# A change to a kernel

A Trainium2 kernel in raw Bass. Each change is traced through the code before it is run; then its result is given, and at the end why.

## The inputs

From the reference program:

~~~python
kernel_name = 'mk_flamingo_gated_d4_seqx_r8_c74a87'
~~~

The reference program's inputs, by name, type and shape:

~~~text
x: float32 [16, 128, 256]
ctx_2048: float32 [16, 128, 256]
mask_BxS2_bk0: bool [16, 128]
g_xattn: float32 [4]
g_ffn: float32 [4]
L0_xattn_decay: float32 []
L0_xattn_W_in: float32 [256, 256]
L0_xattn_b_in: float32 [256]
L0_xattn_W_out: float32 [256, 256]
L0_xattn_b_out: float32 [256]
L0_xattn_gamma: float32 [256]
L0_xattn_beta: float32 [256]
L0_ffn_weight: float32 [256, 256]
L0_ffn_scale_weight: float32 [256]
L0_ffn_bias: float32 [256]
L1_ffn_router_w: float32 [16, 256]
L1_ffn_w_gate: float32 [16, 256, 176]
L1_ffn_w_up: float32 [16, 256, 176]
L1_ffn_w_down: float32 [16, 176, 256]
L1_ffn_sh_gate: float32 [256, 704]
L1_ffn_sh_up: float32 [256, 704]
L1_ffn_sh_down: float32 [704, 256]
L1_ffn_sh_gate_w: float32 [256, 1]
L2_xattn_Wq: float32 [256, 256]
L2_xattn_Wk: float32 [256, 256]
L2_xattn_Wv: float32 [256, 256]
L2_ffn_wa: float32 [256, 16]
L2_ffn_rg: float32 [16, 256, 128]
L2_ffn_rgb: float32 [16, 128]
L2_ffn_rw1: float32 [16, 256, 128]
L2_ffn_rb1: float32 [16, 128]
L2_ffn_rw2: float32 [16, 128, 256]
L2_ffn_rb2: float32 [16, 256]
L2_ffn_sg: float32 [2, 256, 128]
L2_ffn_sgb: float32 [2, 128]
L2_ffn_sw1: float32 [2, 256, 128]
L2_ffn_sb1: float32 [2, 128]
L2_ffn_sw2: float32 [2, 128, 256]
L2_ffn_sb2: float32 [2, 256]
L3_xattn_gamma: float32 []
L3_ffn_gate_weight: float32 [16, 256]
L3_ffn_expert_bias: float32 [16]
L3_ffn_gate_proj: float32 [16, 128, 256]
L3_ffn_up_proj: float32 [16, 128, 256]
L3_ffn_down_proj: float32 [16, 256, 128]
L3_ffn_shared_gate: float32 [128, 256]
L3_ffn_shared_up: float32 [128, 256]
L3_ffn_shared_down: float32 [256, 128]
~~~

## The kernel

This version passes the check below. Parts that the changes do not touch are left out, as marked.

~~~python
import itertools
from contextlib import ExitStack
import concourse.bass as bass
from concourse import mybir
F32 = mybir.dt.float32
BF16 = mybir.dt.bfloat16
I32 = mybir.dt.int32
U8 = mybir.dt.uint8
ALU = mybir.AluOpType
ACT = mybir.ActivationFunctionType
AX = mybir.AxisListType
ds = bass.ds
P = 128
NB = 16
D = 256
C = D // P
NE = 16
W = D + 8
# ... lines 19 to 26 left out
PACKED = (("g_xattn", 4), ("g_ffn", 4), ("decay", 1), ("l0_bin", C), ("l0_gamma", D), ("l0_beta", D),
# ... lines 28 to 31 left out
class Chain:
    def __init__(self, eng, sem, base=0):
        self.eng, self.sem, self.base, self.n = eng, sem, base, 0
    def __call__(self, ins):
        ins.then_inc(self.sem, 1)
        self.n += 1
        self.eng.wait_ge(self.sem, self.base + self.n)
        return ins
def flat(ap):
    return ap.rearrange("p a b -> p (a b)")
class At:
    def __init__(self, k, j=None, steps=NB // 2 - 1):
        self.k, self.j, self.steps = k, j, steps
        self.u = k % 2
    def count(self, each, plus=0):
        if self.j is None:
            return self.k * each + plus
        return self.j * (2 * each) + (self.k * each + plus)
# ... lines 50 to 71 left out
def each_batch_far(eng, body):
    steps = NB // 2 - 2
# ... lines 74 to 83 left out
def _build(nc, io, top):
# ... lines 85 to 87 left out
    bank = [top.enter_context(nc.psum_tensor(f"bank{i}", [P, 512], F32)) for i in range(8)]
    x = sb("x", [P, NB, D])
    xn_wide = sb("xn_wide", [P, NB, W])
# ... lines 91 to 95 left out
    ones = sb("ones", [P, P])
    neg_half = sb("neg_half", [P, 64])
    stats = sb("stats", [P, NB, 6])
    var = sb("var", [P, 2, NB])
# ... lines 100 to 102 left out
    rstd = sb("rstd", [P, NB])
# ... lines 104 to 106 left out
    xs_wide = sb("xs_wide", [P, 2, W])
    xs = xs_wide[:, :, 0:D]
# ... lines 109 to 115 left out
    gbias = sb("gbias", [P, NE * 256], BF16)
# ... lines 117 to 130 left out
    slots_in, slots_out, bias_rows = io["slots_in"], io["slots_out"], io["bias_rows"]
    tg_x = sb("tg_x", [P, 4])
    tg_f = sb("tg_f", [P, 4])
    ZEROS = NE
    FIRST, LAST = 7, 12
    MIDDLE = 7
    ctxT_loaded, pack_loaded, late_loaded, rest_loaded = (
        top.enter_context(nc.semaphore(n)) for n in ("ctxT_loaded", "pack_loaded", "late_loaded", "rest_loaded"))
# ... lines 139 to 151 stand in the diff
        m = MOE[layer]
        n = m["E"] * C * 2 * m["I"]
        kp = m["I"] // m["parts"]
        gu = weights[:, 0:n].rearrange("p (e c i) -> p e c i", e=m["E"], c=C)
        routed_end = n + NE * m["parts"] * D
# ... lines 157 to 164 left out
    def kv_uses(home, end):
        return 16 * sum(kv_home[n] == home for n in range(end))
    def kv_place(home):
        return (row_space[:, 4 * D:6 * D], row_space[:, 6 * D:8 * D], flat(small["l0_win"]), flat(small["l0_wout"]),
                flat(small["l0_w"]))[home]
# ... lines 170 to 174 left out
    def kv_store(act, out, n):
# ... lines 176 to 181 left out
        act.dma_start(io["kv"][:, n, :], kv_place(home)).then_inc(kv_stored[home], 16)
    def load_experts(eng, layer):
        gu, dn, _, _, shared_dn = moe_views(layer)
        eng.dma_start(gu.rearrange("p e c i -> p (e c i)"), io[f"l{layer}_gu"]).then_inc(moe_loaded[layer - 1], 16)
        eng.dma_start(dn, io[f"l{layer}_dn"]).then_inc(moe_loaded[layer - 1], 16)
        eng.dma_start(shared_dn, io[f"l{layer}_sdn"]).then_inc(moe_loaded[layer - 1], 16)
    def carver(layer=None):
        names = [k for k, _ in PACKED]
        begin, end = (sum(n for _, n in PACKED[:names.index(k)]) for k in ("l0_gamma", "l1_router"))
        space, at, limit = (pack, [begin], end) if layer == 1 else (weights, [18 * (C * 2 * 128 + D)], WEIGHTS)
# ... lines 192 to 204 left out
    def pack_span(first, last):
        names = [k for k, _ in PACKED]
        begin, end = (sum(n for _, n in PACKED[:names.index(k) + i]) for i, k in enumerate((first, last)))
        return pack[:, begin:end]
    w_kv = pack_span("l2_wk", "l2_wv").rearrange("p (s c d) -> p s c d", s=2, c=C)
    def setup_and_decay(measure, root, stats_ready, rooted, zeroed):
        with ExitStack() as st:
            sem = lambda n: nc.alloc_semaphore(f"l0a_{n}")
            x_in = [sem(f"x_in{i}") for i in range(4)]
            ctx_in = [sem(f"ctx_in{i}") for i in range(4)]
            (cleared, gates_ready, own, cw_ready, based, beta_added, sums_done, sumT_ready, in_done, inT_ready,
             s_done, s_copied, spread, summed, g_ready, x_ready, w_ready, xs_cleared) = (
                sem(n) for n in ("cleared", "gates", "own", "cw", "based", "beta", "sums", "sumT", "in", "inT",
# ... lines 218 to 232 left out
            first = sum(n for _, n in PACKED[:[k for k, _ in PACKED].index("l0_scale")])
            quarter = lambda i: slice(4 * i, 4 * i + 4)
            w = small["l0_w"]
            block = st.enter_context(nc.Block())
            @block.sync
            def _(sp):
                for i in range(4):
                    sp.dma_start(x[:, quarter(i)], io["x"][:, quarter(i)]).then_inc(x_in[i], 16)
                for i in range(4):
                    sp.dma_start(ctx[:, quarter(i)], io["ctx"][:, quarter(i)]).then_inc(ctx_in[i], 16)
# ... lines 243 to 249 stand in the diff
                act.dma_start(pack[:, first:], io["pack"][:, first:]).then_inc(late_loaded, 16)
                act.dma_start(small["mask"][:], io["mask"]).then_inc(rest_loaded, 16)
                act.dma_start(small["l2_b2"][:], io["l2_b2"]).then_inc(rest_loaded, 16)
                act.wait_ge(pack_loaded, 16)
                nc.scalar.activation(K[:], small["decay"], ACT.Exp, scale=-1.0).then_inc(gates_ready, 1)
# ... lines 255 to 265 left out
            def _(pool):
                nc.gpsimd.memset(ident[:], 0.0).then_inc(cleared, 1)
                nc.gpsimd.memset(ones[:], 1.0).then_inc(cleared, 1)
                nc.gpsimd.memset(neg_half[:], -0.5).then_inc(cleared, 1)
                pool.iota(numbers_i[:], pattern=[[1, ROUTED]], base=0, channel_multiplier=0).then_inc(cleared, 1)
                pool.iota(lanes_i[:], pattern=[[0, 4]], base=1, channel_multiplier=1).then_inc(cleared, 1)
                pool.iota(base_i[:], pattern=[[NB * P, NE]], base=1, channel_multiplier=0).then_inc(cleared, 1)
                pool.iota(token_i[:], pattern=[[4 * P, NB], [1, 4]], base=-int(FAR), channel_multiplier=4
                          ).then_inc(cleared, 1)
                pool.iota(spare_i[:], pattern=[[P, 8]], base=4 * NB * P - int(FAR), channel_multiplier=1
                          ).then_inc(cleared, 1)
                pool.wait_ge(cleared, 8)
                nc.gpsimd.affine_select(out=ident[:], in_=ident[:], compare_op=ALU.not_equal, fill=1.0, base=0,
                                        pattern=[[-1, P]], channel_multiplier=1).then_inc(cleared, 1)
                nc.gpsimd.memset(xs_wide[:], 0.0).then_inc(xs_cleared, 1)
# ... lines 281 to 303 left out
            def _(dve):
# ... lines 305 to 315 left out
                dve.wait_ge(cleared, 9)
# ... lines 317 to 320 left out
                dve.sem_inc(cw_ready, 1)
# ... lines 322 to 366 left out
                for b in range(NB):
# ... lines 368 to 370 left out
                    nc.vector.scalar_tensor_tensor(x[:, b, :], xn[:, b, :], rstd[:, b:b + 1], x[:, b, :], ALU.mult,
# ... lines 372 to 376 left out
            def _(pe):
                pe.wait_ge(cw_ready, 1)
                nc.tensor.matmul(bank[0][:, 32:33], ones[:], cw[:, 0:1], start=True, stop=True)
# ... lines 380 to 397 left out
                nc.tensor.matmul(bank[1][0:NB, D:2 * D], ones[0:1, 0:NB], small["l0_bout"][0:1, :], start=False,
                                 stop=True).then_inc(s_done, 1)
                pe.wait_ge(s_copied, 1)
                for b in range(NB):
                    if b >= 4:
                        pe.wait_ge(summed, b - 3)
                    nc.tensor.matmul(bank[2 + b % 4][:, 0:D], ident[0:NB, b:b + 1].broadcast_to([NB, P]), summary,
# ... lines 405 to 411 left out
    def linear(measure, root, stats_ready, rooted, kept, blocked):
        with ExitStack() as st:
            sem = lambda n: nc.alloc_semaphore(f"l0f_{n}")
            normed, turned, xT_ready, y_ready, biased, added, own = (
                sem(n) for n in ("normed", "turned", "xT", "y", "biased", "added", "own"))
            block = st.enter_context(nc.Block())
# ... lines 418 to 424 stand in the diff
            def _(pool):
                for b in range(NB):
                    pool.wait_ge(normed, b + 1)
                    nc.gpsimd.tensor_tensor(x[:, b, :], x[:, b, :], small["l0_bias"], ALU.add).then_inc(biased, 1)
# ... lines 429 to 436 left out
            def _(pe):
                def turn(b):
                    pe.wait_ge(normed, b + 1)
                    if b >= 2:
                        pe.wait_ge(xT_ready, b - 1)
# ... lines 442 to 445 left out
                for b in range(NB):
                    if b + 1 < NB:
                        turn(b + 1)
                    pe.wait_ge(xT_ready, b + 1)
# ... lines 450 to 458 left out
            def _(act):
                def norm(b):
                    nc.scalar.activation(xn[:, b, :], x[:, b, :], ACT.Identity, bias=offset[:, b:b + 1],
                                         scale=rstd[:, b:b + 1]).then_inc(normed, 1)
                for b in range(3):
                    norm(b)
                for b in range(NB):
# ... lines 466 to 468 left out
                    nc.scalar.copy(flat(xT[:, b % 2]), XT[b % 2][:, 0:D]).then_inc(xT_ready, 1)
# ... lines 470 to 491 left out
    def masked_attention(measure, root, stats_ready, rooted, kept, blocked):
        carve = carver(1)
        with ExitStack() as st:
            sem = lambda n: nc.alloc_semaphore(f"l1a_{n}")
            (normed, turned, xT_ready, s_ready, m_ready, shift_ready, exp_ready, e_turned, eT_ready, y_ready, own,
# ... lines 497 to 504 left out
            bias_raw = carve([P, NE * 2])
            bias_part = [carve([P, NE]).bitcast(BF16) for _ in range(3)]
            b_in, b_parted, b_own, b_out, b_back = (sem(n) for n in ("b_in", "b_part", "b_own", "b_out", "b_back"))
            block = st.enter_context(nc.Block())
            XT, S, ET, Y = bank[0:2], bank[2:4], bank[4:6], bank[6:8]
            def there(b):
# ... lines 511 to 530 stand in the diff
                    if i < 2:
                        pool.wait_ge(b_parted, i + 1)
                        step(nc.gpsimd.tensor_tensor(bias_raw, bias_raw, bias_part[i], ALU.subtract))
                nc.gpsimd.memset(gbias[:], 0.0).then_inc(b_parted, 1)
                nc.gpsimd.memset(three_ones[:], 0.0).then_inc(b_parted, 1)
# ... lines 536 to 544 stand in the diff
                def turn(b):
                    pe.wait_ge(normed, b + 1)
                    if b >= 2:
                        pe.wait_ge(xT_ready, b - 1)
                    for c in range(C):
                        last = nc.tensor.transpose(XT[b % 2][:, c * P:(c + 1) * P], xn[:, b, c * P:(c + 1) * P], ident[:])
                    last.then_inc(turned, 1)
                def scores(b):
                    pe.wait_ge(xT_ready, b + 1)
# ... lines 554 to 583 left out
            def _(act):
                def norm(b):
                    nc.scalar.activation(xn[:, b, :], x[:, b, :], ACT.Identity, bias=offset[:, b:b + 1],
                                         scale=rstd[:, b:b + 1]).then_inc(normed, 1)
                def copy_x(b):
# ... lines 589 to 591 left out
                    nc.scalar.copy(flat(xT[:, b % 2]), XT[b % 2][:, 0:D]).then_inc(xT_ready, 1)
# ... lines 593 to 658 left out
    def many_heads(tiles, scattered):
        H, HD, G, W, N = 32, 8, 4, 32, 8
        ROOT_SCALE = 8192.0
        carve = carver()
        with ExitStack() as st:
# ... lines 664 to 674 stand in the diff
            of_token = slots_out[0:NB * P * 4].rearrange("(t p i) d -> p t i d", p=P, i=4)
            sq = flat(small["l0_win"])
            qk = small["l0_wout"]
            pvT = flat(small["l0_w"])
            mean = [carve([P, 2 * H]) for _ in range(2)]
# ... lines 680 to 684 left out
            v = [carve([P, C, G * 4, W]) for _ in range(2)]
# ... lines 686 to 695 left out
            per_token = lambda a: a.rearrange("p (t e) -> p t e", t=NB)
            rt = dict(rep=per_token(spare[:, 0:NB * PAD]), row=spare[:, NB * PAD:(PAD + 2) * NB].rearrange(
                "p (i t) -> p i t", i=2), prob=per_token(spare2[:, 0:NB * PAD]), before=spare2[:, NB * PAD:NB * PAD + P],
                sel=carve([P, NB, NE]), acc=carve([P, NE * MIDDLE]), go_on=carve([P, NE * MIDDLE]), tiles=tiles,
                lg=second_logits)
# ... lines 701 to 707 stand in the diff
            place = lambda c: slice(2 * HD * c, 2 * HD * c + HD)
            iterations = range(-6, NB + 3)
            def there(b):
                return 0 <= b < NB
            @block.sync
            def _(sp):
                for b in range(NB):
                    if b >= 2:
                        sp.wait_ge(row_added, 4 * (b - 1))
                    sp.dma_start(rows[:, b % 2], of_token[:, b]).then_inc(ready[b % 2], 16)
                    for n in ((), (0, 1), ())[b] if b < 3 else (b - 1,):
                        if n < KV_HEADS.start:
                            sp.dma_start(kv[:, n], io["kv"][:, n, :].rearrange("p (s d) -> p s d", s=2)
                                         ).then_inc(kv_in[n % 4], 16)
                gu, dn, _, _, shared_dn = moe_views(2)
                gu, each = flat(gu.rearrange("p e c i -> p e (c i)")), C * 2 * MOE[2]["I"]
                sp.dma_start(gu[:, NB * each:], io["l2_gu"][:, NB * each:]).then_inc(moe_loaded[1], 16)
                sp.dma_start(shared_dn, io["l2_sdn"]).then_inc(moe_loaded[1], 16)
                sp.dma_start(dn, io["l2_dn"]).then_inc(moe_loaded[1], 16)
                for t0, t1 in ((0, 12), (12, NB)):
                    sp.wait_ge(scaled, 2 * t1)
                    sp.wait_ge(v_ready, C * t1)
                    sp.dma_start(gu[:, t0 * each:t1 * each], io["l2_gu"][:, t0 * each:t1 * each]
                                 ).then_inc(moe_loaded[1], 16)
            @block.gpsimd
            def _(pool):
                nc.gpsimd.memset(rowmask[:], 1.0).then_inc(mask_ready, 1)
                for i in range(2):
                    nc.gpsimd.memset(v[i][:], 0.0).then_inc(mask_ready, 1)
                pool.wait_ge(mask_ready, 3)
                for i in range(2):
                    for c in range(C):
                        nc.gpsimd.memset(v[i][:, c, :, 2 * HD * c + HD], 1.0).then_inc(mask_ready, 1)
                pool.wait_ge(mask_ready, 7)
                for g in range(G):
                    rm = rowmask[32 * g:32 * g + 32]
                    nc.gpsimd.affine_select(out=rm, in_=rm, compare_op=ALU.is_ge, fill=0.0, base=0,
                                            pattern=[[-HD, 4]], channel_multiplier=1).then_inc(mask_ready, 1)
                pool.wait_ge(mask_ready, 11)
                for g in range(G):
                    rm = rowmask[32 * g:32 * g + 32]
                    nc.gpsimd.affine_select(out=rm, in_=rm, compare_op=ALU.is_ge, fill=0.0, base=HD - 1,
                                            pattern=[[HD, 4]], channel_multiplier=-1).then_inc(mask_ready, 1)
                pool.wait_ge(mask_ready, 15)
                make_before(pool, rt, tri_ready)
                step = Chain(pool, pool_own)
                def scatter(t, i):
                    if (t, i) == (0, 0):
                        pool.wait_ge(placed, 2)
                    pool.indirect_dma_start(out=slots_in, in_=xn_wide[:, t, :], in_offset=None,
# ... lines 758 to 760 left out
                def rstds(b):
                    pool.wait_ge(var_ready, b + 5)
                    nc.gpsimd.tensor_tensor(rr[:, b % 2, :], vv[:, b % 2, :], neg_half[:, 0:2],
                                            ALU.pow).then_inc(rstd_ready, 1)
# ... lines 765 to 788 left out
            def _(pe):
                def small_results_taken(b):
                    if there(b - 3):
                        pe.wait_ge(l_ready, b - 2)
                    else:
                        pe.wait_ge(xT_ready, b + 4)
                    if b == count_in:
                        pe.wait_ge(cnt_copied, 1)
# ... lines 797 to 812 left out
                def values(b, c):
# ... lines 814 to 818 left out
                    for g in range(G):
                        for j in range(4):
                            last = nc.tensor.matmul(PV[W * j:W * j + W, g * P:(g + 1) * P],
                                                    v[b % 2][:, c, 4 * g + j, :], e[:, G * c + g, j, :],
                                                    start=(c == 0 and g == 0), stop=(c == C - 1),
                                                    skip_group_check=True, tile_position=(0, W * j))
                    last.then_inc(pv_done, 1)
                def turn_qk(b):
# ... lines 827 to 829 left out
                    else:
                        pe.wait_ge(xT_ready, 2)
# ... lines 832 to 841 left out
                def turn_x(b):
# ... lines 843 to 846 left out
                    elif b == -2:
                        pe.wait_ge(xT_ready, 1)
# ... lines 849 to 851 left out
                            last = nc.tensor.transpose(T[:, c * P:(c + 1) * P], xs[:, (b + 3) % 2, c * P:(c + 1) * P],
                                                       ident[:])
                    if there(b - 3):
                        pe.wait_ge(r_normed, b - 2)
                        for c in range(C):
# ... lines 857 to 864 stand in the diff
                        pe.wait_ge(sel_ready, 1)
# ... lines 866 to 872 stand in the diff
                    last.then_inc(lg_ready, 1)
                def project(b):
                    pe.wait_ge(xT_ready, b + 1)
                    if b >= 2:
# ... lines 877 to 880 left out
                for b in iterations:
# ... lines 882 to 889 left out
                    if there(b):
                        scores(b, 1)
                    if there(b + 3) or there(b - 3):
                        turn_x(b)
# ... lines 894 to 902 stand in the diff
                    act.wait_ge(s_ready, N * b + G * c + g + 1)
                    if g == 0 and b:
                        act.wait_ge(pv_done, C * (b - 1) + c + 1)
                    nc.scalar.activation(e[:, G * c + g].rearrange("p j q -> p (j q)"), S[g][:], ACT.Exp,
# ... lines 907 to 912 left out
                def copy_x(b):
# ... lines 914 to 919 left out
                    nc.scalar.copy(xxT[:, half].rearrange("p i q -> p (i q)"),
                                   T[:, half.start * D:half.stop * D]).then_inc(xT_ready, 1)
                def copy_v(b):
# ... lines 923 to 929 left out
                    if there(b - 3):
                        act.wait_ge(lg_ready, b - 2)
                        nc.scalar.activation(second_logits[:, b - 3, :], T[:, D:D + NE], ACT.Exp, scale=-1.0
                                             ).then_inc(l_ready, 1)
# ... lines 934 to 941 left out
                for n in KV_HEADS:
                    act.wait_ge(kv_done, n + 1)
                    nc.scalar.copy(flat(kv[:, n]), S[n % 4][:]).then_inc(kv_copied, 1)
                act.wait_ge(mask_ready, 7)
                act.wait_ge(kv_copied, NB)
                for b in iterations:
# ... lines 948 to 958 stand in the diff
            @block.vector
            def _(dve):
                nc.vector.memset(mv[:], 1.0).then_inc(cleared, 1)
                nc.vector.memset(rt["prob"], FILL).then_inc(cleared, 1)
                nc.vector.memset(best[:], FILL).then_inc(cleared, 1)
                dve.wait_ge(cleared, 3)
                dve.wait_ge(mask_ready, 15)
                def add_row(b, i):
                    if i == 0:
                        dve.wait_ge(ready[b % 2], 16 * (b // 2 + 1))
                    else:
                        dve.wait_ge(row_added, 4 * b + i)
                    nc.vector.scalar_tensor_tensor(x[:, b, :], rows[:, b % 2, i, :], weight[:, b, i:i + 1],
                                                   x[:, b, :], ALU.mult, ALU.add).then_inc(row_added, 1)
                means = itertools.count(1)
                def moments(sides, at):
                    for _, b in sides:
                        nc.vector.bn_stats(stats[:, b, :], x[:, b, :]).then_inc(mean_ready, 1)
                    for side, b in sides:
                        dve.wait_ge(mean_ready, next(means))
                        nc.vector.bn_aggr(mv[:, at % 2, side, :], stats[:, b, :]).then_inc(mean_ready, 1)
                    dve.wait_ge(mean_ready, [next(means) for _ in sides][-1])
                    nc.vector.tensor_scalar(vv[:, at % 2, :], mv[:, at % 2, :, 1], LN_EPS, None, ALU.add
                                            ).then_inc(var_ready, 1)
# ... lines 983 to 987 left out
                def route_norm(b):
                    nc.vector.tensor_scalar(xn[:, b, :], x[:, b, :], mv[:, b % 2, 1, 0:1], rr[:, b % 2, 1:2],
                                            ALU.subtract, ALU.mult).then_inc(r_normed, 1)
                def squares_sum(b):
# ... lines 992 to 994 left out
                    nc.vector.tensor_reduce(mean[b % 2][:], sq.rearrange("p (h d) -> p h d", d=HD), AX.X,
                                            ALU.add).then_inc(own, 1)
                def mean_of_squares(b):
                    m = mean[b % 2]
                    dve.wait_ge(own, b + 1)
                    nc.vector.tensor_scalar(m[:], m[:], 1.0 / HD, 1e-6, ALU.mult, ALU.add).then_inc(sum_ready, 1)
                def scale(b, i):
# ... lines 1002 to 1006 left out
                    nc.vector.tensor_tensor(qk[:, i].rearrange("p (h d) -> p h d", h=H),
                                            raw.rearrange("p (h d) -> p h d", d=HD),
                                            rn[b % 2][:, i * H:(i + 1) * H].unsqueeze(2).broadcast_to([P, H, HD]),
                                            ALU.mult).then_inc(scaled, 1)
                def spread(b):
# ... lines 1012 to 1014 left out
                    nc.vector.tensor_tensor(qm[b % 2][:],
                                            T[:, 0:D].rearrange("p (c q) -> p c q", c=C).unsqueeze(2)
                                            .broadcast_to([P, C, 4, P]),
                                            rowmask[:].unsqueeze(1).unsqueeze(3).broadcast_to([P, C, 4, P]),
                                            ALU.mult).then_inc(q_spread, 1)
                    nc.vector.tensor_copy(flat(kT[b % 2]), T[:, D:2 * D]).then_inc(k_ready, 1)
# ... lines 1021 to 1024 left out
                def divide(b):
                    dve.wait_ge(i_ready, b + 1)
                    nc.vector.tensor_tensor(o[:].rearrange("p (c k) d -> p k c d", c=C),
                                            each[:, :, 0:HD].rearrange("p (k c) d -> p k c d", c=C),
                                            inv[:].rearrange("p (k c) -> p k c", c=C).unsqueeze(3)
                                            .broadcast_to([P, 4 * G, C, HD]), ALU.mult).then_inc(o_ready, 1)
                def finish(b):
                    dve.wait_ge(o_ready, b + 1)
                    nc.vector.scalar_tensor_tensor(x[:, b, :], flat(o), tg_x[:, 2:3], x[:, b, :], ALU.mult,
                                                   ALU.add).then_inc(added, 1)
                route_step = Chain(dve, route_own)
                def choosing():
                    dve.wait_ge(l_ready, MIDDLE)
# ... lines 1038 to 1055 stand in the diff
                    if there(b + 4):
                        norm(b + 4)
                    if there(b - 2):
# ... lines 1059 to 1065 stand in the diff
                        scale(b + 1, 0)
                    if there(b + 2):
# ... lines 1068 to 1086 stand in the diff
                        add_row(b + 5, 2)
                    if there(b - 1):
                        divide(b - 1)
                    if there(b + 5):
# ... lines 1091 to 1097 stand in the diff
                    if there(b + 5):
                        dve.wait_ge(row_added, 4 * (b + 6))
                        sides.append((0, b + 5))
                    if there(b - 1):
                        dve.wait_ge(added, b)
# ... lines 1103 to 1108 stand in the diff
        carve = carver()
        with ExitStack() as st:
            sem = lambda n: nc.alloc_semaphore(f"l3a_{n}")
            (factors, normed, k_ready, v_ready, s_ready, m_ready, m_turned, xm_ready, st_ready, e_ready, pv_done,
             pv_copied, o_turned, i_ready, o_ready, back, added, mask_ready, cleared, own, measured, var_ready,
             rooted, r_normed, r_turned, rx_ready, l_ready, l_taken, tri_ready, marked, sel_ready, counted, cnt_copied,
             route_own, placed, pool_own, padded, c_turned, c_copied, bias_ready, b_added, joined, scaled, summed, head_var, late_own,
             late_rooted) = (
                sem(n) for n in ("f", "normed", "k", "v", "s", "m", "mt", "xm", "st", "e", "pv", "pvc", "ot", "i", "o",
                                 "back", "added", "mk", "clr", "own", "meas", "rvar", "rooted", "rnormed", "rturned",
                                 "rx", "l", "ltaken", "tri", "marked", "sel", "counted", "cntc", "rown", "placed",
# ... lines 1120 to 1140 left out
            count_in = (11, 15)
            scatter_in = {12: 4, 13: 6, 14: 6, 15: 20}
# ... lines 1143 to 1149 left out
            block = st.enter_context(nc.Block(no_gpsimd_drain=True))
# ... lines 1151 to 1168 left out
            def scores_at(t):
                first = t + AHEAD
# ... lines 1171 to 1177 left out
            def steps():
                for t in range(-AHEAD, N * (NB + 2) + 2):
                    yield t, t // N, t % N
            def there(b):
                return 0 <= b < NB
# ... lines 1183 to 1190 left out
            def _(pool):
# ... lines 1192 to 1214 left out
                nc.gpsimd.memset(half[:], 1.0).then_inc(mask_ready, 1)
                nc.gpsimd.memset(minus[:], 0.0).then_inc(mask_ready, 1)
                for i in range(2):
                    nc.gpsimd.memset(v[i][:], 1.0).then_inc(mask_ready, 1)
                pool.wait_ge(mask_ready, 4)
                for g in range(G):
                    rows = slice(32 * g, 32 * g + 32)
                    nc.gpsimd.affine_select(out=half[rows], in_=half[rows], compare_op=ALU.is_ge, fill=0.0, base=0,
                                            pattern=[[-HD, 2]], channel_multiplier=1).then_inc(mask_ready, 1)
                    nc.gpsimd.affine_select(out=minus[rows], in_=minus[rows], compare_op=ALU.not_equal, fill=-1.0,
                                            base=-HD, pattern=[[HD, 2]], channel_multiplier=1).then_inc(mask_ready, 1)
                pool.wait_ge(mask_ready, 4 + 2 * G)
                for g in range(G):
                    rows = slice(32 * g, 32 * g + 32)
                    nc.gpsimd.affine_select(out=half[rows], in_=half[rows], compare_op=ALU.is_ge, fill=0.0,
                                            base=HD - 1, pattern=[[HD, 2]], channel_multiplier=-1
                                            ).then_inc(mask_ready, 1)
                pool.wait_ge(mask_ready, 4 + 3 * G)
# ... lines 1233 to 1254 left out
                def roots(r):
                    pool.wait_ge(var_ready, r + 1)
                    if r >= 2:
                        pool.wait_ge(r_normed, r - 1)
# ... lines 1259 to 1261 left out
                def scatter(t, i):
                    if i == 0 and t in (0, FIRST):
                        pool.wait_ge(placed, 2 if t == 0 else 4)
# ... lines 1265 to 1290 left out
            def _(pe):
                def logits_taken(b):
                    if there(b - 3):
                        pe.wait_ge(l_taken, b - 2)
                    if b in count_in:
                        pe.wait_ge(cnt_copied, count_in.index(b) + 1)
                def turn_routed(r):
                    pe.wait_ge(r_normed, r + 1)
# ... lines 1299 to 1301 left out
                def logits(r):
# ... lines 1303 to 1306 left out
                    last.then_inc(l_ready, 1)
                def count(g):
                    chosen = rt["sel"][:, slice(*groups[g])]
                    n = NE * (groups[g][1] - groups[g][0])
                    pe.wait_ge(tri_ready, 2)
                    pe.wait_ge(sel_ready, g + 1)
                    nc.tensor.matmul(T[:, L + NE:L + NE + n], rt["before"][:], flat(chosen), start=True, stop=True)
                    nc.tensor.matmul(T[:, L + NE + n:L + NE + 2 * n].rearrange("p (e t) -> p e t", e=NE), ones[:],
                                     chosen.rearrange("p t e -> p e t"), start=True, stop=True).then_inc(counted, 1)
# ... lines 1316 to 1717 left out
    def place_tokens(layer, dve, step, rt, t0, t1, counted, PRE, CNT, placed):
# ... lines 1719 to 1726 left out
        dve.wait_ge(*counted)
# ... lines 1728 to 1741 left out
        nc.vector.tensor_scalar(row_in[:, sl, 0:k], best[:, sl, 0:k], -1.0, None, ALU.add).then_inc(placed, 1)
        nc.vector.tensor_scalar(xn_wide[:, sl, D:D + 4], best[:, sl, 0:4], TAG * layer, None, ALU.add).then_inc(placed, 1)
        yield
    def rank_experts(layer, dve, step, rt):
        routed = shape_of(layer)[1]
        count, cum, spare = (rt["tiles"][:, i, :] for i in range(3))
# ... lines 1748 to 1792 left out
    def make_before(pool, rt, tri_ready):
        nc.gpsimd.memset(rt["before"][:], 1.0).then_inc(tri_ready, 1)
        pool.wait_ge(tri_ready, 1)
        nc.gpsimd.affine_select(out=rt["before"][:], in_=rt["before"][:], compare_op=ALU.is_gt, fill=0.0, base=0,
                                pattern=[[1, P]], channel_multiplier=-1).then_inc(tri_ready, 1)
    def mixture(layer, rt, carve, t0, scattered, late=0):
        m = MOE[layer]
        I, parts = m["I"], m["parts"]
# ... lines 1801 to 1808 left out
        with ExitStack() as st:
            sem = lambda n: nc.alloc_semaphore(f"m{layer}_{n}")
# ... lines 1811 to 1818 left out
            route_own, sel_ready, counted, tri_ready, placed, tiles_listed = (
                sem(n) for n in ("r_own", "sel", "counted", "tri", "placed", "tiles"))
            normed, f_turned, f_xT, l_ready, taken, to_act, act_done, marked = (
# ... lines 1822 to 1832 left out
            block = st.enter_context(nc.Block(no_gpsimd_drain=True))
# ... lines 1834 to 1861 left out
            class Tile:
# ... lines 1863 to 1866 left out
                def there(self):
                    return self.j is not None or 0 <= self.c < total
                def count(self, plus=1):
                    return self.c + plus if self.j is None else self.j * U + (self.c + plus)
# ... lines 1871 to 1880 left out
            def each_step(eng, step):
                for c in range(U):
                    step(Tile(c))
                with eng.Fori(0, turns) as j:
# ... lines 1885 to 1889 left out
            def _(pool):
                if layer < 3:
                    make_before(pool, rt, tri_ready)
# ... lines 1893 to 1895 left out
                if layer == 1:
                    pool.wait_ge(zeroed, 16 * ZEROS)
                for t in range(t0 - late // k, NB):
                    if t in [g[0] for g in groups]:
                        pool.wait_ge(placed, 2 * [g[0] for g in groups].index(t) + 2)
                    for i in range(k):
                        if layer < 3 and i % 2 == 0:
                            pool.wait_ge(sh_gated, send_from + ((t - t0) * k + i) // 2)
                        pool.indirect_dma_start(out=slots_in, in_=xn_wide[:, t, :], in_offset=None,
                                                out_offset=bass.IndirectOffsetOnAxis(ap=row_in[:, t, i:i + 1], axis=0)
                                                ).then_inc(scattered, 16)
                for n in range(total):
                    pool.wait_ge(y_copied, n + 3)
                    pool.wait_ge(places, n + 1)
                    pool.indirect_dma_start(out=slots_out, in_=y[:, n % U, :], in_offset=None,
                                            out_offset=bass.IndirectOffsetOnAxis(ap=y_rows[:, n % U:n % U + 1], axis=0)
# ... lines 1912 to 1919 stand in the diff
                    sp.reg_load(held, n.of(tile_block))
                    at = sp.snap(held, min_val=0, max_val=NE * NB - 1)
                    if n.j is not None:
                        sp.wait_ge(turned, n.count(1 - U))
                        sp.wait_ge(picked, n.count(1 - U))
# ... lines 1925 to 1933 left out
            def _(pe):
# ... lines 1935 to 1944 left out
                def logits(b):
# ... lines 1946 to 1951 left out
                    last.then_inc(l_ready, 1)
# ... lines 1953 to 2013 left out
                def count(g):
                    if layer < 3:
                        pe.wait_ge(tri_ready, 2)
                    pe.wait_ge(sel_ready, g + 1)
                    if g:
                        pe.wait_ge(placed, 2 * g)
                    chosen = rt["sel"][:, slice(*groups[g])]
                    nc.tensor.matmul(PRE[g].rearrange("p t e -> p (t e)"), rt["before"][:], flat(chosen), start=True,
                                     stop=True)
                    nc.tensor.matmul(CNT[g], ones[:], chosen.rearrange("p t e -> p e t"), start=True,
                                     stop=True).then_inc(counted, 1)
                turn_pair(0)
                for n in range(len(chunks) + 2):
# ... lines 2027 to 2044 left out
                    if n == list_at:
                        pe.wait_ge(ranked, 1)
                        nc.tensor.matmul(LIST, ones[0:NE, :], ranks_of(rt)[2], start=True, stop=True).then_inc(listed, 1)
# ... lines 2048 to 2064 left out
                def gate_up(n, e):
                    out = GU[n.c % 2][:, 0:2 * I]
                    pe.wait_ge(xT_ready, n.count())
# ... lines 2068 to 2073 left out
                def turn_h(n):
                    pe.wait_ge(h_ready, n.count())
# ... lines 2076 to 2079 left out
                def down(n, e):
                    pe.wait_ge(hT_ready, n.count())
                    pe.wait_ge(y_copied, n.count())
# ... lines 2083 to 2099 left out
            def _(act):
                lg = rt["lg"]
                def front_copy(b):
                    act.wait_ge(f_turned, b + 1)
                    if b >= 2:
                        act.wait_ge(l_ready, b - 1 if b < ahead else b)
                    nc.scalar.copy(flat(front_x(b)), front_T(b)[:, 0:D]).then_inc(f_xT, 1)
# ... lines 2107 to 2113 left out
                if not fronted:
                    act.wait_ge(l_ready, ahead)
                    for home in (0, 1):
                        act.wait_ge(kv_stored[home], kv_uses(home, KV_ATTENTION.stop))
                def copy_pair(p):
# ... lines 2119 to 2121 left out
                    nc.scalar.copy(flat(sh_x[p % sh_sets]), s_XT[:]).then_inc(sh_xT, 1)
# ... lines 2123 to 2168 left out
            def _(dve):
# ... lines 2170 to 2233 left out
                choice, placement = ([part(g) for g in range(len(groups))] for part in (choosing, placing))
# ... lines 2235 to 2285 left out
                def hidden(n):
                    dve.wait_ge(sg_ready, n.count())
                    nc.vector.tensor_tensor(h[:, n.c % 2, :], h[:, n.c % 2, :], GU[n.c % 2][:, I:2 * I],
                                            ALU.mult).then_inc(h_ready, 1)
                def copy_y(n):
                    dve.wait_ge(y_ready, n.count())
# ... lines 2292 to 2299 left out
                def add_up(n):
                    dve.wait_ge(picked, n.count())
                    nc.vector.tensor_reduce(place[:, n.c % 4:n.c % 4 + 1], found[:, n.c % 2, :], AX.X,
                                            ALU.add).then_inc(totalled, 1)
                def put(n):
                    u = n.c % U
                    dve.wait_ge(totalled, n.count())
# ... lines 2307 to 2315 left out
    def combine_last():
        n = 4
        with ExitStack() as st:
            sem = lambda n: nc.alloc_semaphore(f"c3_{n}")
# ... lines 2320 to 2330 left out
            def _(act):
                for t in range(0, NB, 2):
                    act.wait_ge(added, place(t + 1, n - 1))
                    act.dma_start(io["out"][:, t:t + 2, :], x[:, t:t + 2, :]).then_inc(out_stored, 16)
# ... lines 2335 to 2361 left out
    def front():
        with nc.cleanup_on_exit():
# ... lines 2364 to 2367 left out
            def measure(dve, i):
# ... lines 2369 to 2371 left out
                nc.vector.tensor_tensor(var[:, 0, s], stats[:, s, 1], stats[:, s, 4], ALU.subtract).then_inc(mean_own, 1)
                nc.vector.tensor_tensor(var[:, 1, s], stats[:, s, 2], stats[:, s, 5], ALU.add).then_inc(mean_own, 1)
                dve.wait_ge(mean_own, 6 * i + 3)
                nc.vector.tensor_tensor(var[:, 0, s], var[:, 0, s], var[:, 0, s], ALU.mult).then_inc(mean_own, 1)
                nc.vector.tensor_scalar(var[:, 1, s], var[:, 1, s], 1.0 / D, LN_EPS, ALU.mult, ALU.add).then_inc(mean_own, 1)
# ... lines 2377 to 2380 left out
            def root(pool, i):
                s = half(i)
                pool.wait_ge(measured, i + 1)
                nc.gpsimd.tensor_tensor(rstd[:, s], var[:, 1, s], neg_half[:, 0:8], ALU.pow).then_inc(rooted, 1)
                pool.wait_ge(rooted, 2 * i + 1)
                nc.gpsimd.tensor_tensor(offset[:, s], nmean[:, s], rstd[:, s], ALU.mult).then_inc(rooted, 1)
# ... lines 2387 to 2392 left out
def kernel(**inputs):
# ... lines 2394 to 2415 left out
    arrays = {
        "x": i["x"].transpose(1, 0, 2), "ctx": i["ctx_2048"].transpose(1, 0, 2),
        "ctxT": i["ctx_2048"].reshape(NB, P, C, P).transpose(3, 0, 2, 1),
        "mask": np.broadcast_to(i["mask_BxS2_bk0"][None], (P, NB, P)),
# ... lines 2420 to 2431 left out
        "l2_gub": np.concatenate([i["L2_ffn_rgb"], i["L2_ffn_rb1"]], axis=1).reshape(P, NE * 2),
# ... lines 2433 to 2446 left out
    io, sent = {}, {}
    for name, a in arrays.items():
        a = np.ascontiguousarray(a)
        sent[f"in_{name}"] = a
        io[name] = nc.dram_tensor(f"in_{name}", a.shape, mybir.dt.from_np(a.dtype), kind="ExternalInput").ap()
# ... lines 2452 to 2457 stand in the diff
    got = run(nc, [sent], core_ids=[0]).results[0]["out_x"]
    return got.transpose(1, 0, 2)
~~~

## The check

Each version is built for the chip and then run in the instruction-level simulator with its race detector on. The run must end, and the outputs must be finite and agree with the reference within bounds. A version can fail by a data race, a semaphore race, a deadlock, NaN or inf, wrong values, a read of memory that it has not written, or a refusal by the build. The simulator fills memory that was never written with NaN and refuses most reads of bytes that still belong to an earlier tile.

## Change 1, to the kernel above

~~~diff
--- before.py
+++ after.py
@@ -139,13 +139,14 @@
     moe_loaded = [top.enter_context(nc.semaphore(f"moe_loaded{i}")) for i in range(3)]
     out_stored = top.enter_context(nc.semaphore("out_stored"))
     zeroed = top.enter_context(nc.semaphore("zeroed"))
+    strip_ready = top.enter_context(nc.semaphore("strip_ready"))
     kv_done, kv_copied = (top.enter_context(nc.semaphore(n)) for n in ("kv_done", "kv_copied"))
     kv_stored = [top.enter_context(nc.semaphore(f"kv_stored{i}")) for i in range(5)]
-    def write_zeros(eng, first, end):
-        of_block = slots_in.rearrange("(t p) d -> p t d", p=P)
-        for e in range(first, end):
-            eng.dma_start(of_block[:, e * NB:(e + 1) * NB, :], xs_wide[:, 0:1, :].broadcast_to([P, NB, W])
-                          ).then_inc(zeroed, 16)
+    def write_zeros(eng):
+        of_block = slots_in.rearrange("(b p t) d -> b p (t d)", p=P, t=NB)
+        strip = io["zeros"].rearrange("(a n) -> a n", a=1).broadcast_to([P, NB * W])
+        for e in range(NE):
+            eng.dma_start(of_block[e], strip).then_inc(zeroed, 16)
     MOE = {1: dict(E=20, I=176, parts=2, k=4, E_I=704), 2: dict(E=18, I=128, parts=1, k=2, E_I=256),
            3: dict(E=17, I=128, parts=1, k=4, E_I=128)}
     def moe_views(layer):
@@ -243,7 +244,8 @@
                 sp.dma_start(ctxT[:], io["ctxT"]).then_inc(ctxT_loaded, 16)
                 load_experts(sp, 1)
                 sp.wait_ge(xs_cleared, 1)
-                write_zeros(sp, 0, 2)
+                sp.dma_start(io["zeros"].rearrange("(a n) -> a n", a=NB // 2), flat(xs_wide[0:NB // 2])
+                             ).then_inc(strip_ready, 16)
             @block.scalar
             def _(act):
                 act.dma_start(pack[:, 0:first], io["pack"][:, 0:first]).then_inc(pack_loaded, 16)
@@ -418,7 +420,8 @@
             XT, Y = bank[0:2], bank[2:6]
             @block.sync
             def _(sp):
-                write_zeros(sp, 2, 7)
+                sp.wait_ge(strip_ready, 16)
+                write_zeros(sp)
                 for home in (2, 3):
                     sp.wait_ge(kv_stored[home], kv_uses(home, KV_SETUP.stop))
             @block.gpsimd
@@ -511,20 +514,12 @@
                 return 0 <= b < NB
             @block.sync
             def _(sp):
-                sp.dma_start(bias_raw, io["l2_gub"]).then_inc(b_in, 16)
-                for i in range(3):
-                    sp.wait_ge(b_parted, i + 1)
-                    sp.dma_start(bias_rows[i].rearrange("(p j) -> p j", j=NE * 2), bias_part[i]).then_inc(b_out, 16)
-                sp.wait_ge(b_out, 48)
-                sp.wait_ge(b_parted, 7)
-                sp.dma_start(gbias[0:3], bias_rows).then_inc(b_back, 16)
-                write_zeros(sp, 7, 10)
-                sp.wait_ge(b_back, 16)
                 for home in (3, 4):
                     sp.wait_ge(kv_stored[home], kv_uses(home, KV_LINEAR.stop))
             @block.gpsimd
             def _(pool):
                 step = Chain(pool, b_own)
+                pool.dma_start(bias_raw, io["l2_gub"]).then_inc(b_in, 16)
                 pool.wait_ge(b_in, 16)
                 for i in range(3):
                     nc.gpsimd.tensor_copy(bias_part[i], bias_raw).then_inc(b_parted, 1)
@@ -536,9 +531,13 @@
                 pool.wait_ge(b_parted, 5)
                 nc.gpsimd.memset(three_ones[0:3], 1.0).then_inc(b_parted, 1)
                 pool.wait_ge(b_parted, 6)
-                pool.sem_inc(b_parted, 1)
+                for i in range(3):
+                    pool.dma_start(bias_rows[i].rearrange("(p j) -> p j", j=NE * 2), bias_part[i]).then_inc(b_out, 16)
+                pool.wait_ge(b_out, 48)
+                pool.dma_start(gbias[0:3], bias_rows).then_inc(b_back, 16)
                 root(pool, 8)
                 root(pool, 9)
+                pool.wait_ge(b_back, 16)
             @block.tensor
             def _(pe):
                 pe.wait_ge(ctxT_loaded, 16)
@@ -664,11 +663,11 @@
             sem = lambda n: nc.alloc_semaphore(f"l2a_{n}")
             (normed, turned, xT_ready, p_ready, squared, sum_ready, root_ready, scaled, qk_turned, q_spread, k_ready,
              lg_ready, v_ready, s_ready, e_ready, pv_done, pvT_ready, turned_back, i_ready, o_ready, added, own,
-             pool_own, tri_ready, sel_ready, cnt_copied, placed, route_own, mask_ready, row_added, var_ready, rstd_ready, mean_ready, l_ready, r_normed, cleared) = (
+             pool_own, tri_ready, sel_ready, cnt_copied, placed, route_own, mask_ready, row_added, var_ready, rstd_ready, mean_ready, l_ready, r_normed, cleared, counted) = (
                 sem(n) for n in ("normed", "turned", "xT", "p", "sq", "sum", "root", "scaled", "qkt", "q", "k", "lg",
                                  "v", "s", "e", "pv", "pvT", "back", "i", "o", "added", "own", "pown", "tri", "sel",
                                  "cntc", "placed", "rown", "mk", "rowadd",
-                                 "var", "rstd", "mean", "lready", "rnormed", "clr"))
+                                 "var", "rstd", "mean", "lready", "rnormed", "clr", "counted"))
             ready = [sem(f"ready{u}") for u in range(2)]
             kv_in = [sem(f"kv_in{i}") for i in range(4)]
             kv = weights[:, 0:NB * 2 * D].rearrange("p (t s d) -> p t s d", t=NB, s=2)
@@ -701,7 +700,7 @@
             n_counts = NE * MIDDLE
             counts = spare[:, 0:2 * n_counts]
             count_in = MIDDLE + 4
-            scatter_in = {count_in + 2: 2, count_in + 3: 4, count_in + 4: 4, count_in + 5: 4}
+            scatter_in = {count_in + 3: 4, count_in + 4: 4, count_in + 5: 4, count_in + 6: 2}
             assert sum(scatter_in.values()) == 2 * MIDDLE
             block = st.enter_context(nc.Block(no_gpsimd_drain=True))
             S, PV, PROJ, T = bank[0:4], bank[4], bank[5:7], bank[7]
@@ -857,8 +856,7 @@
                             last = nc.tensor.transpose(T[:, D + c * P:D + (c + 1) * P],
                                                        xn[:, b - 3, c * P:(c + 1) * P], ident[:])
                     last.then_inc(turned, 1)
-                def count_and_route(b):
-                    pe.wait_ge(xT_ready, b + 4)
+                def count(b):
                     if b == count_in:
                         chosen = rt["sel"][:, 0:MIDDLE]
                         pe.wait_ge(tri_ready, 2)
@@ -866,7 +864,10 @@
                         nc.tensor.matmul(T[:, D + NE:D + NE + n_counts], rt["before"], flat(chosen), start=True,
                                          stop=True)
                         nc.tensor.matmul(T[:, D + NE + n_counts:D + NE + 2 * n_counts].rearrange(
-                            "p (e t) -> p e t", e=NE), ones[:], chosen.rearrange("p t e -> p e t"), start=True, stop=True)
+                            "p (e t) -> p e t", e=NE), ones[:], chosen.rearrange("p t e -> p e t"), start=True, stop=True
+                            ).then_inc(counted, 1)
+                def route_logits(b):
+                    pe.wait_ge(xT_ready, b + 4)
                     for c in range(C):
                         last = nc.tensor.matmul(T[:, D:D + NE], xT[:, 1, c, :], router[:, c, :], start=(c == 0),
                                                 stop=(c == C - 1))
@@ -894,9 +895,10 @@
                     if there(b):
                         values(b, 0)
                     if there(b - 3):
-                        count_and_route(b)
+                        route_logits(b)
                     if there(b + 3):
                         project(b + 3)
+                    count(b)
             @block.scalar
             def _(act):
                 def exps(b, c, g):
@@ -948,11 +950,11 @@
                     for n in range(N):
                         if there(b):
                             exps(b, *divmod(n, G))
-                        if n == 0 and there(b - 1):
+                        if n == 2 and there(b - 1):
                             copy_sums(b - 1)
-                        if n == 4 and (there(b + 3) or there(b - 3)):
+                        if n == 6 and (there(b + 3) or there(b - 3)):
                             copy_x(b)
-                        if n == 6 and (there(b + 1) or there(b - 3)):
+                        if n == 7 and (there(b + 1) or there(b - 3)):
                             copy_v(b)
                     if there(b + 3):
                         square(b + 3)
@@ -1038,18 +1040,17 @@
                     yield from sigmoid_scores(route_step, rt, 0, MIDDLE)
                     yield from choose(2, dve, route_step, rt, 0, MIDDLE, sel_ready)
                 def placing():
-                    dve.wait_ge(l_ready, count_in - 2)
+                    dve.wait_ge(counted, 1)
                     nc.vector.tensor_copy(counts, T[:, D + NE:D + NE + 2 * n_counts]).then_inc(cnt_copied, 1)
+                    yield
                     yield from place_tokens(2, dve, route_step, rt, 0, MIDDLE, (cnt_copied, 1),
                                             counts[:, 0:n_counts].rearrange("p (t e) -> p t e", e=NE),
                                             counts[:, n_counts:2 * n_counts].rearrange("p (e t) -> p e t", e=NE), placed)
                     yield from share_out(2, route_step, rt, 0, MIDDLE)
                 choice, placement = choosing(), placing()
-                def route(b):
-                    if count_in - 2 < b <= count_in:
-                        next(choice, None)
-                    if b > count_in:
-                        next(placement, None)
+                def some(steps, n):
+                    for _ in itertools.islice(steps, n):
+                        pass
                 def norms(b):
                     if -4 <= b <= NB + 1:
                         dve.wait_ge(rstd_ready, b + 5)
@@ -1059,7 +1060,7 @@
                         route_norm(b - 2)
                 for b in iterations:
                     if b == count_in + 1:
-                        route(b)
+                        next(placement)
                     if there(b + 2):
                         squares_sum(b + 2)
                     if there(b + 1):
@@ -1068,19 +1069,13 @@
                         mean_of_squares(b + 2)
                     if there(b + 1):
                         scale(b + 1, 1)
-                    route(b)
                     for i in range(2):
                         if there(b + 5):
                             add_row(b + 5, i)
                     if b < -1:
                         norms(b)
-                    route(b)
                     if there(b + 1):
                         spread(b + 1)
-                    route(b)
-                    if b == count_in:
-                        for _ in choice:
-                            pass
                     if there(b - 1):
                         invert(b - 1)
                     if there(b + 5):
@@ -1091,7 +1086,8 @@
                         add_row(b + 5, 3)
                     if there(b - 1):
                         finish(b - 1)
-                    route(b)
+                    if b == count_in:
+                        some(choice, None)
                     if b >= -1:
                         norms(b)
                     sides = []
@@ -1103,6 +1099,11 @@
                         sides.append((1, b - 1))
                     if sides:
                         moments(sides, b + 1)
+                    if b == count_in - 1:
+                        some(choice, 3)
+                    if b > count_in:
+                        some(placement, {1: 2, 2: 3}.get(b - count_in, 1))
+                some(placement, None)
     def channel_heads(rt, scattered):
         H, HD, L = 8, 16, D
         G, N, AHEAD, SB, TB = 4, 8, 14, 3, 3
@@ -1912,8 +1913,6 @@
                                             ).then_inc(stored[n % U], 16)
             @block.sync
             def _(sp):
-                if layer == 1:
-                    write_zeros(sp, 10, ZEROS)
                 held = sp.alloc_register(f"block{layer}")
                 blocks = slots_in.rearrange("(b p) d -> p b d", p=P)
                 def load(n):
@@ -2452,6 +2451,7 @@
     io["out"] = nc.dram_tensor("out_x", [P, NB, D], F32, kind="ExternalOutput").ap()
     io["slots_in"] = nc.dram_tensor("slots_in", [NE * NB * P, W], F32, kind="Internal").ap()
     io["slots_out"] = nc.dram_tensor("slots_out", [ROUTED * P, D], F32, kind="Internal").ap()
+    io["zeros"] = nc.dram_tensor("zeros", [NB * W], F32, kind="Internal").ap()
     io["kv"] = nc.dram_tensor("kv", [P, NB, 2 * D], F32, kind="Internal").ap()
     io["bias_rows"] = nc.dram_tensor("bias_rows", [3, NE * 2 * P], BF16, kind="Internal").ap()
     build(nc, io)
~~~

### Trace

1. Diff inventory.
- `strip_ready` is a new top-level semaphore. `write_zeros(eng)` now issues 16 DRAM-to-DRAM DMAs from `io["zeros"]` into `slots_in`, on `zeroed`.
- Setup, sync: one DMA from `xs_wide[0:8]` into `io["zeros"]`. Linear, sync: wait on `strip_ready`, then all zeroing.
- Masked attention: the DMAs of `bias_raw`, `bias_part`, `bias_rows` and `gbias` move from sync to gpsimd. The seventh `b_parted` increment is gone.
- Layer 2: new `counted`, later `scatter_in`, and `count_and_route` split into `route_logits` and `count`. The scalar copies move to n = 2, 6 and 7, and the Vector choice and placement are repaced.
- Mixture 1 loses its zeroing. `io["zeros"]` of NB*W floats is declared.

2. Shapes of the strip. W = 264, so `zeros` holds 16*264 = 4224 floats. Viewed with a = 8 it is [8, 528], and `flat(xs_wide[0:8])` is [8, 2*264] = [8, 528]. `slots_in` has 16*16*128 = 32768 rows. "(b p t) d -> b p (t d)" with p = 128 and t = 16 gives b = 16 and rows of 16*264 = 4224, which equals the broadcast strip. The first block covers rows 0..2047, block 7 covers 14336..16383, and the last covers 30720..32767. Every row is named once. The destination does not repeat an element; only the source does, which the Trainium skill's DMA page allows.

3. Who writes the strip before it is read? Gpsimd runs `memset(xs_wide[:], 0.0).then_inc(xs_cleared, 1)`, sync waits `xs_cleared` 1, and the DMA increments `strip_ready` by 16. Linear's sync queue waits for the full 16 before the first read of `io["zeros"]`. The same wait ends the read of `xs_wide`, well before layer 2 writes `xs`. Write before read holds in DRAM as well.

4. Is the count of `zeroed` still met? Before: 2+5+3+6 = 16 DMAs. Now: `for e in range(NE)` gives 16, so 256 in all. Mixture 1 has `pool.wait_ge(zeroed, 16 * ZEROS)` = 256 before its first scatter. All increments must arrive, so no partial count can pass. Removing the mixture's call leaves no printed wait unmet.

5. Bias path on gpsimd. `bias_raw` arrives on `b_in` 16. Copy 0 makes `b_parted` 1, then comes a wait and a chained subtract; copy 1 makes 2, with the same again; copy 2 makes 3. The two memsets make 4 and 5, wait 5, `three_ones[0:3]` makes 6, wait 6. Do the DMAs see finished `bias_part` data? The wait of 6 needs all six completions, the three copies included, so yes. `gbias` is also cleared by then, so the load of its first three rows cannot be overwritten by the memset.

6. The round trip through DRAM. Three DMAs put 48 on `b_out`, and `pool.wait_ge(b_out, 48)` is the full sum, so sharing one semaphore hides nothing. `gbias[0:3]` is [3, 4096], and `bias_rows` is [3, 2*16*128] = [3, 4096]. dtypes are equal (BF16), so no cast arises. `b_back` is waited at the end. `root(8)` and `root(9)` start later, but the three transfers wait on nothing from Vector or Tensor, so no cycle forms. Only the removed sync lines used `b_parted` 7 in the printed lines; other waiters could sit in left-out lines.

7. Scalar order in many_heads, trip b = 5. Exps 0..2, then `copy_sums(4)`, then 3..6, `copy_x(5)`, 7, `copy_v(5)`. Exp n = 4 waits `pv_done` 2*4+2 = 10, so sums copied after n = 2 remain ahead of it. `copy_x` now needs scores up to n = 6. Tensor emits `scores(b, 1)` before `turn_x(b)`, so those scores do not depend on that copy. `route_logits(5)` waits `xT_ready` 9, which is `copy_x(5)`, and `copy_v(5)` waits `lg_ready` 3 after it. For b below 0 and above 15 there are no exps and the copies still run in the same order. No cycle is visible.

8. Choice and count, b = 11. `some(choice, 3)` at b = 10 waits `l_ready` 7, which comes from `copy_v(9)`. At b = 11 Vector finishes the choice after `finish(10)`. Tensor reaches `count(11)` after `route_logits(11)` and `project(14)`, waiting `sel_ready` 1. `project(14)` waits `xT_ready` 15 = `copy_x(11)`; its xs was normed in Vector's trip 10. Nothing there needs Vector past the choice, apart from unseen lines 877-880.

9. Does `count(11)` overwrite anything live in bank 7? Logits use columns 256..271, and counts use 272..495, since 2*112 = 224. The bytes are disjoint and below 512. `start=True` clears only written bits, and the logits group is complete, so its data stays.

10. Is the bank itself shared in time? `lg_ready` 9 fires with `route_logits(11)`, and Scalar then reads T[:, 256:272] in `copy_v(11)`. `count(11)` has no wait on `l_ready` 9. The old order put both matmul groups before `lg_ready`. Vector's copy of the counts now waits only `counted` 1, where it waited `l_ready` 9 before. The Trainium skill's PSUM page says two engines in one bank and quadrant in the same cycle collide, even at disjoint columns. No printed line orders these, so this stays an open risk. For an actual overlap, the count would have to run during the 16-column read. It needs `sel_ready`, which follows the whole remainder of the choice on Vector, while the read follows exp 7 on Scalar.

11. Reuse of T after the count. `small_results_taken(11)` waits `l_ready` 9 and `cnt_copied` 1, which keeps later transposes off both results. `next(placement)` at b = 12 is Vector's first act in that trip: it waits `counted`, copies, and yields. `place_tokens` then waits `(cnt_copied, 1)`. The copy precedes `spread(13)`, so Tensor is released in time.

12. Placement against the scatters. `scatter_in` is {14: 4, 15: 4, 16: 4, 17: 2}, sum 14 = 2*MIDDLE, and `iterations` ends at 18. By the end of b = 13 the generator has resumed 3+3 = 6 times, and at 14 once more. `(t, i) == (0, 0)` waits `placed` 2. If `placed` came in trip 15 or later, Vector's `norms(15)` would need `rstds(15)` from a gpsimd queue held at the scatter. The yields in lines 1719-1741 and gpsimd's loop are left out, so this cannot be counted. `some(placement, None)` emits whatever remains.

13. Weighing. The strip, the zero count and the bias path close exactly. Two places stay partly open: the pace of `placed`, and bank 7 between `count(11)` and the scalar read, which shares no byte and probably no time. The riskiest new access is the count matmul. Its bytes are closed by the column offset `D + NE`, and its reuse by `cnt_copied` 1; the bank order is closed by no line. The forecast is a narrow pass, with a PSUM bank conflict as the first alternative and a deadlock at the scatter behind it.

Verdict before the run: it passes the check (chance of passing: 57 in 100).

### Result

The version failed with a data race.

~~~text
PsumBankConflict: PSUM bank conflict (core 0): Activation READ(bank7) and the earlier PE WRITE(bank7) both use PSUM bank 7, partitions 0-31, and nothing orders them: the earlier instruction is PE instruction #1967 and engine Activation is only synchronized with PE instructions through #1963.
Prior Instruction I-5757 :  PE Matmult out=[dt.float32@bank7_set+384:[[512, 128], [1, 112]]] in=[dt.float32@weights_set+23156:[[23808, 128], [1, 16], [16, 7]], dt.float32@ones_set:[[128, 128], [1, 128]]] start_tensor_calc=True stop_tensor_calc=True tile_size=(128, 128) tile_position=(0, 0)  update:S[l2a_counted]++1
Current Instruction I-6522 : ACT Activation wait:S[l2a_lg]>=9 out=[dt.float32@pack_set+139:[[4482, 128], [1, 16]]] in=[dt.float32@bank7_set+256:[[512, 128], [1, 16]], 0, -1, 0] func=ActivationFunctionType.Exp  update:S[l2a_lready]++1
~~~

## Trying a fix

Step 10 found it: PE #1967, the `l2a_counted` matmul at bank7+384, is unordered with Activation's read at bank7+256, which waits only `l2a_lg` 9. `count(11)` must wait for `l_ready` 9; waiting there also orders Vector's later counts copy.

~~~diff
--- before.py
+++ after.py
@@ -859,4 +859,5 @@
                 def count(b):
                     if b == count_in:
+                        pe.wait_ge(l_ready, b - 2)
                         chosen = rt["sel"][:, 0:MIDDLE]
                         pe.wait_ge(tri_ready, 2)
~~~

`copy_v(11)` raises `l_ready` to 9 when its read of bank 7 completes, so both count matmuls now follow it. The read needs `lg_ready` 9 and the scores of trip 11, all issued by Tensor before `count(11)`; no cycle shows. Vector's copy follows `counted`, hence the read too. The remaining risk is the pace of `placed` against the scatters from trip 14, which rests on left-out yields and may have been hidden by the first fault. A pass is likelier. Chance of passing: 82 in 100.

The patched version passed the check.

The pass confirms that one wait on `l_ready` cures the fault in the simulator; the patched version was not run on a chip. It also shows that the repaced scatters, which the forecast feared, end without deadlock. The forecast's claim that Tensor issues all of trip 11's scores before `count(11)` rests partly on left-out lines, since only `scores(b, 1)` is printed.

## Why change 1 failed

The rule that decides the case is the one step 10 takes from the PSUM page: two engines that use one bank in the same 32-partition quadrant must be ordered, even at disjoint columns. On a chip an overlap raises `PSUM_COLLISION` and mostly corrupts the read.

Before the change the count matmuls stood ahead of the logits matmuls. Matmuls complete in program order, so the `lg_ready` increment that released Scalar's read covered them too. Splitting `count_and_route` removed that cover.

The trace in hindsight. Step 10 reached the exact pair and wrote "No printed line orders these", then called it "an open risk" because `sel_ready` follows the rest of the choice on Vector while the read follows exp 7 on Scalar. That let relative speed stand in for order. `sel_ready` carries nothing about Scalar's ninth read: the choice needs only `l_ready` 7. Step 13 repeated the error with "shares no byte and probably no time", although step 10 had cited the bank rule that makes disjoint columns no defence. The missing `l_ready` wait in `count` was enough to forecast this failure.

Step 10 noticed that Vector's copy had lost its wait for `l_ready` 9 but did not pursue it. In the failing version no printed line orders Vector's and Scalar's reads of bank 7 either. The patched version orders them.

The deadlock at the scatter that steps 12 and 13 feared is not a fault of the patched version: the patch leaves the pacing alone, and that version passed.

To carry over. When matmuls move from before to after the instruction whose semaphore releases a reader of the same PSUM bank, check that something now orders them after that reader's completion, or that reader after theirs, unless the two use different quadrants. Disjoint columns and likely timing do not order them.
